# A change to a kernel

A Trainium2 kernel in Tile. Each change is traced through the code before it is run; then its result is given, and at the end why.

## The inputs

From the reference program:

~~~python
kernel_name = 'mk_gnn_ffn_d2_gnn_r16_7f3113'
~~~

The reference program's inputs, by name, type and shape:

~~~text
x: float32 [6250, 256]
src: int32 [106250]
dst: int32 [106250]
edge_attr_64: float32 [106250, 64]
L0_gnn_Wq: float32 [256, 256]
L0_gnn_bq: float32 [256]
L0_gnn_Wk: float32 [256, 256]
L0_gnn_bk: float32 [256]
L0_gnn_Wv: float32 [256, 256]
L0_gnn_bv: float32 [256]
L0_gnn_Wskip: float32 [256, 256]
L0_gnn_bskip: float32 [256]
L0_gnn_Wgate: float32 [1, 768]
L0_gnn_bgate: float32 [1]
L0_gnn_ln_w: float32 [256]
L0_gnn_ln_b: float32 [256]
L0_gnn_prelu_a: float32 []
L0_ffn_W_gat: float32 [256, 16]
L0_ffn_att_src: float32 [4, 4]
L0_ffn_att_dst: float32 [4, 4]
L0_ffn_b_gat: float32 [16]
L0_ffn_ln_gamma: float32 [16]
L0_ffn_ln_beta: float32 [16]
L0_ffn_W1: float32 [4, 256, 512]
L0_ffn_b1: float32 [4, 512]
L0_ffn_W2: float32 [4, 512, 256]
L0_ffn_b2: float32 [4, 256]
L0_ffn_edge_index: int32 [2, 65536]
L1_gnn_W: float32 [256, 256]
L1_gnn_W_e: float32 [64, 256]
L1_gnn_att_src: float32 [8, 32]
L1_gnn_att_dst: float32 [8, 32]
L1_gnn_att_edge: float32 [8, 32]
L1_gnn_bias: float32 [256]
L1_gnn_gamma: float32 [256]
L1_gnn_beta: float32 [256]
L1_ffn_Wr: float32 [256, 8]
L1_ffn_br: float32 [8]
L1_ffn_W1: float32 [8, 256, 256]
L1_ffn_b1: float32 [8, 256]
L1_ffn_g1: float32 [8, 256]
L1_ffn_be1: float32 [8, 256]
L1_ffn_m1: float32 [8, 256]
L1_ffn_v1: float32 [8, 256]
L1_ffn_W2: float32 [8, 256, 256]
L1_ffn_b2: float32 [8, 256]
L1_ffn_g2: float32 [8, 256]
L1_ffn_be2: float32 [8, 256]
L1_ffn_m2: float32 [8, 256]
L1_ffn_v2: float32 [8, 256]
L1_ffn_Wo: float32 [8, 256, 256]
L1_ffn_bo: float32 [8, 256]
~~~

## The kernel

This version passes the check below. Parts that the changes do not touch are left out, as marked.

~~~python
from contextlib import ExitStack
import concourse.bass as bass
import concourse.tile as tile
from concourse import mybir
FT = mybir.dt.float32
FR = mybir.dt.float32r
BF = mybir.dt.bfloat16
I32 = mybir.dt.int32
AF = mybir.ActivationFunctionType
OP = mybir.AluOpType
AX = mybir.AxisListType.X
SP = mybir.EngineType.SP
N, F, E = 6250, 256, 106250
W = 125
NW = N // W
# ... lines 16 to 18 left out
SA = 18
# ... lines 20 to 27 left out
class Net:
    def __init__(self, tc, I, O):
        self.tc, self.nc, self.I, self.O = tc, tc.nc, I, O
# ... lines 31 to 182 left out
    def window_tiles(self, pool, name, nw, S, first):
        D = type("Win", (), {})()
        D.S, D.nw = S, nw
# ... lines 186 to 195 left out
    def windows(self, D, tp, edges, G):
        nc = self.nc
        nw, S, row, first = D.nw, D.S, D.row, D.first is not None
# ... lines 199 to 209 left out
        for g0 in range(0, nw, G):
# ... lines 211 to 226 left out
            for j, at in ((0, 0), (1, S + 1)):
                nc.vector.tensor_tensor(D.fl[:, g0:g0 + n, j], d[:, :, 1:S + 1],
                                        d[:, :, at:at + 1].to_broadcast([128, n, S]), op=OP.not_equal)
# ... lines 230 to 243 left out
        nc, psum = self.nc, self.psum
# ... lines 245 to 324 left out
    def windows_a(self, tp):
        yield from self.unsorted_edges(tp)
        D = self.winA
# ... lines 328 to 330 left out
    def windows_b(self, tp):
# ... lines 332 to 336 left out
        D = self.winB
# ... lines 338 to 340 left out
        nc, S, psum = self.nc, D.S, self.psum
# ... lines 342 to 384 left out
        nc, S = self.nc, D.S
        oh = pool.tile([128, W, SA], BF, name="oh", tag="oh", bufs=2)
# ... lines 387 to 400 left out
    def any_edges(self, name, edges, tiles, H, V, table, logits, values, scale=1.0, init=None):
# ... lines 402 to 490 left out
        nc, tc, I = self.nc, self.tc, self.I
        self.qv = self.dram("qv", [N, 512])
        G = 5
# ... lines 494 to 573 left out
        nc, I = self.nc, self.I
# ... lines 575 to 595 left out
    def layer_a(self, side, anyorder=False):
        nc, tc, I = self.nc, self.tc, self.I
        D, S, H, GS = self.winA, SA, 4, 3
        NGR = S // GS
        es = ExitStack()
        pool = es.enter_context(tc.tile_pool(name="la", bufs=1))
# ... lines 602 to 604 left out
        def gather(w, g):
            t = pool.tile([128, GS, 516], FT, name="G", tag="G", bufs=12)
            St[w].setdefault("G", []).append(t)
            for s in range(GS):
                nc.gpsimd.indirect_dma_start(
                    out=t[:, s, 0:512], out_offset=None, in_=self.qv,
                    in_offset=bass.IndirectOffsetOnAxis(ap=D.src[:, w, g * GS + s:g * GS + s + 1], axis=0))
        def pre(w):
            st = St[w]
            oh, oht, steps = self.one_hot(pool, D, w, FR)
            st["oht"], st["oh"] = oht, oh
            def ks1():
                k2 = st["k2"]
                nc.vector.tensor_tensor(k2[:, 1], st["psk"][:, 0:256], k2[:, 0].bitcast(FT), op=OP.subtract)
            return [ks_load(w), lambda: ks0(w), ks1] + steps
# ... lines 620 to 646 left out
        def kexp(w, s):
            st = St[w]
            p = self.psum.tile([128, 2, F], FT, name="ps_kx", tag="kx", bufs=3)
            st["kx", s] = p
            for i in range(2):
                for j in (1, 0):
                    nc.tensor.matmul(p[:, i], st["oht"][:, s + i], st["k2"][:, j], start=j == 1, stop=j == 0)
        def qk(w, s):
# ... lines 655 to 660 left out
            q = st["G"][s // GS][:, s % GS]
# ... lines 662 to 666 left out
        def soft(w):
            st = St[w]
            sa, s0, s1, s2 = self.soft(pool, D, w, st["L"], H, 0.125)
            def s3():
                yield from s2()
                for g in range(NGR):
                    nc.scalar.activation(st["G"][g][:, :, 512:516], st["L"][:, :, g * GS:(g + 1) * GS].rearrange("p h s -> p s h"),
                                         AF.Exp, scale=0.125)
            return [sa, s0, s1, s3]
        def scale(w, g):
            G = St[w]["G"][g]
            v = G[:, :, 256:448].rearrange("p s (h d) -> p s h d", h=3)
            nc.vector.tensor_tensor(v, v, G[:, :, 512:515].unsqueeze(3).to_broadcast([128, GS, 3, 64]), op=OP.mult)
            for a in range(GS):
                nc.scalar.activation(G[:, a, 448:512], G[:, a, 448:512], AF.Copy, scale=G[:, a, 515:516])
        def agg(w, s):
# ... lines 683 to 685 left out
            nc.tensor.matmul(st["acc"], st["ohf", s // 6][:, s % 6], st["G"][s // GS][:, s % GS, 256:516], start=s == 0, stop=s == S - 1)
# ... lines 687 to 736 left out
                yield
                nc.vector.scalar_tensor_tensor(t, t, nm[:, 1:2], A.lb, op0=OP.mult, op1=OP.add)
                rn = pool.tile([W, F], FT, name="rn", tag="rn")
                nc.scalar.activation(rn, t, AF.Relu, scale=-1.0)
                yield
                nc.vector.scalar_tensor_tensor(t, t, 0.0, st["xr"], op0=OP.max, op1=OP.add)
                st["t"], st["rn"] = t, rn
            def p4():
                x1 = pool.tile([W, F], FT, name="x1", tag="x1")
                s = pool.tile([W, 1], FT, name="x1s", tag="x1s")
                nc.vector.scalar_tensor_tensor(x1, st["rn"], A.nal, st["t"], op0=OP.mult, op1=OP.add, accum_out=s)
                nc.sync.dma_start(self.x1[w * W:(w + 1) * W], x1)
                yield
                st["nm"] = center(x1, s, "pb")
                st["x1"] = x1
            def p5():
                nm = st["nm"]
                nc.vector.reciprocal(nm[:, 1:2], nm[:, 1:2])
                yield
                nc.vector.tensor_tensor(nm[:, 0:1], nm[:, 0:1], nm[:, 1:2], op=OP.mult)
                xn = pool.tile([W, F], FT, name="xn2", tag="xn2")
                nc.scalar.activation(xn, st["x1"], AF.Identity, bias=nm[:, 0:1], scale=nm[:, 1:2])
                st["xn"] = xn
            def p6():
                p = self.psum.tile([128, 2, W], FT, name="ps_x", tag="misc")
                for c in range(2):
                    nc.tensor.transpose(p[:, c], st["xn"][:, 128 * c:128 * c + 128], self.ident[:W, :W])
                xt = pool.tile([128, 2, W], FT, name="xtB", tag="xtB", bufs=2)
                nc.scalar.activation(xt, p, AF.Copy)
                nc.sync.dma_start(self.xnB[w], xt)
                st["xt"] = xt
            def p7():
                ph = self.psum.tile([W, 24], FT, name="ps_h", tag="misc")
                for c in range(2):
                    nc.tensor.matmul(ph, st["xt"][:, c], A.wx[:, c], start=c == 0, stop=c == 1)
                st["ph"] = ph
            def p8():
                nc.vector.tensor_copy(self.hB[:, w], st["ph"])
                nc.sync.dma_start(self.tabB[w * W:(w + 1) * W], self.hB[:, w, 0:20])
                St[w] = None
            return [p0, p1, p2, p3, p4, p5, p6, p7, p8]
        if anyorder:
            kd = self.dram("anyAk", [N, F])
            sd = self.dram("anyAs", [N, F])
            for w in range(NW):
                ks_load(w)()
                p = ks_product(w)
                t = pool.tile([W, 512], FT, name="kst", tag="kst")
                nc.scalar.activation(t, p, AF.Copy)
                nc.sync.dma_start(kd[w * W:(w + 1) * W], t[:, 0:F])
                nc.sync.dma_start(sd[w * W:(w + 1) * W], t[:, F:512])
            def logits(tp, g, dst, t, L, rows):
                k = rows("kr", kd, dst, F)
                for h in range(H):
                    jk = tp.tile([128, 64], FT, name="jk", tag="jk")
                    nc.vector.scalar_tensor_tensor(jk, g[:, 64 * h:64 * h + 64], 1.0, k[:, 64 * h:64 * h + 64],
                                                   op0=OP.mult, op1=OP.mult, accum_out=L[:, h:h + 1])
            _, ac = self.any_edges("anyA", I["ed"], -(-E // 128), H, F, self.qv, logits, lambda g: g[:, 256:512], 0.125)
            for w in range(NW):
                acc = pool.tile([W, 260], FT, name="acs", tag="acs")
                nc.sync.dma_start(acc, ac[w * W:(w + 1) * W])
                sk = pool.tile([W, F], FT, name="skip", tag="skip", bufs=3)
                nc.sync.dma_start(sk, sd[w * W:(w + 1) * W])
                St[w].update(acc=acc, skip=sk)
                for f in post(w):
                    self.all_of(f)
            for _ in side:
                pass
            es.close()
            return
        for g in range(NGR):
            gather(0, g)
        for f in pre(0):
            f()
        kexp(0, 0)
        kexp(0, 2)
        P = [post(w) for w in range(NW)]
        for w in range(NW + 3):
            on, last, nxt = w < NW, 1 <= w <= NW, w + 1 < NW
            plan = [[] for _ in range(S)]
# ... lines 817 to 852 stand in the diff
        wx = pool.tile([128, 2, 24], FT, name="wx")
        nc.sync.dma_start(wx[:, :, 0:16], I["W_gat"].rearrange("(c p) n -> p c n", p=128))
        for j, n in ((16, "att_s"), (20, "att_d")):
            a = pool.tile([128, 16], FT, name="wx" + n)
            self.bcast_row(a, I[n], 16, 128)
            t = pool.tile([128, 2, 16], FT, name="wxt" + n)
            nc.vector.tensor_tensor(t, wx[:, :, 0:16], a.unsqueeze(1).to_broadcast([128, 2, 16]), op=OP.mult)
            nc.vector.tensor_reduce(wx[:, :, j:j + 4], t.rearrange("p c (h e) -> p c h e", h=4), op=OP.add, axis=AX)
        return wx
    def experts_b(self, pool, wp):
        nc, I = self.nc, self.I
        w1 = wp.tile([128, 4, 2, 512], FT, name="ew1")
        nc.sync.dma_start(w1, I["B_W1"].rearrange("e (c p) n -> p e c n", p=128))
        w2 = wp.tile([128, 4, 4, F], FT, name="ew2")
        nc.sync.dma_start(w2, I["B_W2"].rearrange("e (c p) n -> p e c n", p=128))
        b1 = wp.tile([128, 4, 4], FT, name="eb1")
        nc.sync.dma_start(b1, I["B_b1"].rearrange("e (c p) -> p e c", p=128))
        b2 = self.bias_rows("eb2", I["B_b2"], 4 * F, wp)
        yield 0
        for g0 in range(0, NW, 4):
            n = min(4, NW - g0)
            xT = pool.tile([128, 4, 2, W], FT, name="xTB", tag="xTB", bufs=2)
            nc.sync.dma_start(xT[:, :n], self.xnB[g0:g0 + n].rearrange("n p c k -> p n c k"))
            for e in range(4):
                hT = pool.tile([128, 4, 4, W], FT, name="hT", tag="hT", bufs=2)
                for m in range(4):
                    p = self.psum.tile([128, 4, W], FT, name="ps_e1", tag="mm", bufs=2)
                    for c in range(2):
                        nc.tensor.matmul(p[:, :n], w1[:, e, c, 128 * m:128 * m + 128], xT[:, :n, c],
                                         start=c == 0, stop=c == 1)
                    nc.scalar.activation(hT[:, m, :n], p[:, :n], AF.Gelu, bias=b1[:, e, m:m + 1])
                    yield g0
                for t in range(n):
                    p = self.psum.tile([W, F], FT, name="ps_e2", tag="mm", bufs=2)
                    nc.tensor.matmul(p, self.onesb[:, :W], b2[:, e * F:(e + 1) * F], start=True, stop=False)
                    for m in range(4):
                        nc.tensor.matmul(p, hT[:, m, t], w2[:, e, m], start=False, stop=m == 3)
                    y = pool.tile([W, F], FT, name="ye", tag="ye", bufs=3)
                    nc.scalar.activation(y, p, AF.Copy)
                    nc.sync.dma_start(self.yB[(g0 + t) * W:(g0 + t + 1) * W, e], y)
                    yield g0 + (t + 1 if e == 3 else 0)
        while True:
            yield NW
    def layer_c_weights(self, pool):
        nc, I = self.nc, self.I
        wc = pool.tile([128, 2, 272], FT, name="wc")
        nc.sync.dma_start(wc[:, :, 0:F], I["C_W"].rearrange("(c p) n -> p c n", p=128))
        for j, n in ((256, "C_as"), (264, "C_ad")):
            a = pool.tile([128, F], FT, name="wc" + n)
            self.bcast_row(a, I[n], F, 128)
            t = pool.tile([128, 2, F], FT, name="wct" + n)
            nc.vector.tensor_tensor(t, wc[:, :, 0:F], a.unsqueeze(1).to_broadcast([128, 2, F]), op=OP.mult)
            nc.vector.tensor_reduce(wc[:, :, j:j + 8], t.rearrange("p c (h e) -> p c h e", h=8), op=OP.add, axis=AX)
        return wc
    def layer_b(self, side, anyorder=False):
        nc, tc, I = self.nc, self.tc, self.I
        D, S, H = self.winB, SB, 4
        es = ExitStack()
        pool = es.enter_context(tc.tile_pool(name="lb", bufs=2))
        wp = es.enter_context(tc.tile_pool(name="lbw", bufs=1))
        ex = self.experts_b(pool, wp)
        next(ex)
        wc = self.layer_c_weights(wp)
        rows = {}
        for n, k in (("b_gat", 16), ("B_g", 16), ("B_b", 16)):
            rows[n] = wp.tile([W, k], FT, name="r" + n)
            self.bcast_row(rows[n], I[n], k)
        tri = wp.tile([W, 4, 4], FT, name="tri")
        nc.gpsimd.memset(tri, 1.0)
        nc.gpsimd.affine_select(tri, tri, pattern=[[1, 4], [-1, 4]], base=0, channel_multiplier=0,
                                compare_op=OP.is_gt, fill=0.0)
        zero = wp.tile([W, 25], FT, name="zag")
        nc.vector.memset(zero, 0.0)
        es_all = wp.tile([W, NW, 4], FT, name="esa")
        nc.vector.tensor_tensor(es_all, self.hB[:, :, 16:20], self.hB[:, :, 20:24], op=OP.add)
        nc.vector.scalar_tensor_tensor(es_all, es_all, 0.2, es_all, op0=OP.mult, op1=OP.max)
        ad = wp.tile([W, NW, 8], FT, name="ada")
        nc.vector.tensor_copy(ad[:, :, 0:4], self.hB[:, :, 20:24])
        nc.vector.tensor_copy(ad[:, :, 4:8], es_all)
        ad3 = wp.tile([W, NW, 3, 8], BF, name="ad3")
        self.split3(wp, ad, ad3[:, :, 0], ad3[:, :, 1], ad3[:, :, 2], [W, NW, 8], "ad3s")
        St = [dict() for _ in range(NW)]
        def gather(w):
# ... lines 936 to 955 left out
                nc.vector.tensor_tensor(L[:, :, 0:S], st["G"][:, :, 16:20].rearrange("p s h -> p h s"), a8[:, 0:4], op=OP.add)
# ... lines 957 to 1086 left out
        gather(0)
        i = 0
        while wq:
# ... lines 1090 to 1092 left out
            if i + 1 < NB:
                bg.insert(2, lambda i=i: gather(i + 1))
# ... lines 1095 to 1109 left out
        nc, I = self.nc, self.I
# ... lines 1111 to 1143 left out
        nc, I = self.nc, self.I
# ... lines 1145 to 1166 left out
            nc.vector.tensor_tensor(t, t, v["be"], op=OP.add)
# ... lines 1168 to 1198 left out
    def layer_c(self, anyorder=False):
        nc, tc, I = self.nc, self.tc, self.I
        D, S, H, GS = self.winA, SA, 8, 3
        NGR = S // GS
# ... lines 1203 to 1219 left out
        def gather(w, g):
            t = pool.tile([128, GS, 264], FT, name="GC", tag="GC", bufs=12)
            St[w].setdefault("G", []).append(t)
            for s in range(GS):
                nc.gpsimd.indirect_dma_start(
                    out=t[:, s], out_offset=None, in_=self.tabC,
                    in_offset=bass.IndirectOffsetOnAxis(ap=D.src[:, w, g * GS + s:g * GS + s + 1], axis=0))
        def pre(w):
            st = St[w]
            oh, oht, steps = self.one_hot(pool, D, w)
            st["oh"] = oh
            def ad():
                p = self.psum.tile([128, S, 24], FT, name="ps_ad", tag="kx", bufs=3)
                for s in range(S):
                    nc.tensor.matmul(p[:, s], oht[:, s], ad3[:, w].rearrange("p j c -> p (j c)"), start=True, stop=True)
                a8 = pool.tile([128, 8, S], FT, name="a8", tag="a8", bufs=2)
                nc.vector.tensor_reduce(a8, p.rearrange("p s (j c) -> p c s j", j=3), op=OP.add, axis=AX)
                L = pool.tile([128, H, S + 1], FT, name="L", tag="L", bufs=2)
                nc.vector.memset(L[:, :, S:S + 1], -BIG)
                ae = pool.tile([128, H, S], FT, name="ae", tag="ae", bufs=2)
                v = nc.values_load(D.row[0:1, w:w + 1], engines=[SP], min_val=0, max_val=E,
                                   skip_runtime_bounds_check_because="a count of edges, clamped by its making")
                nc.sync.dma_start(ae, ap_of(self.aeT, v, [[S, 128], [EP, 8], [1, S]]))
                nc.vector.tensor_tensor(L[:, :, 0:S], ae, a8, op=OP.add)
                st["L"] = L
            return steps + [ad]
        def logits(w, g):
            st = St[w]
            L = st["L"][:, :, g * GS:(g + 1) * GS]
            nc.vector.tensor_tensor(L, L, st["G"][g][:, :, 256:264].rearrange("p s h -> p h s"), op=OP.add)
# ... lines 1250 to 1252 left out
        def agg(w):
# ... lines 1254 to 1258 left out
            def s3():
                self.all_of(s2)
                for g in range(NGR):
                    nc.scalar.activation(st["G"][g][:, :, 256:264], st["L"][:, :, g * GS:(g + 1) * GS].rearrange("p h s -> p s h"), AF.Exp)
# ... lines 1263 to 1268 left out
            def scale(g):
                def f():
                    v = st["G"][g][:, :, 0:256].rearrange("p s (h d) -> p s h d", h=H)
                    nc.vector.tensor_tensor(v, v, st["G"][g][:, :, 256:264].unsqueeze(3).to_broadcast([128, GS, H, 32]),
# ... lines 1273 to 1275 left out
                    for s in range(GS):
                        n = g * GS + s
# ... lines 1278 to 1364 left out
        for g in range(NGR):
            gather(0, g)
        next(ex)
        for f in pre(0):
            f()
        per = 2
        for w in range(NW + 2):
            plan = [[] for _ in range(S)]
            def at(s, f, *a):
                plan[s].append((f, a))
            if 1 <= w <= NW:
                for s, f in zip((0, 0, 2, 2, 4, 6, 8, 8, 10, 12, 14, 16), agg(w - 1)):
                    at(s, f)
            if w >= 2:
                for s, f in zip((1, 5, 9), post(w - 2)):
                    at(s, f)
            if w + 1 < NW:
                for s, f in zip((9, 11, 12, 13, 15), pre(w + 1)):
                    at(s, f)
                for s, g in zip((7, 9, 11, 13, 15, 17), range(NGR)):
                    at(s, gather, w + 1, g)
            if w < NW:
                for g in range(NGR):
                    at(3 * g, logits, w, g)
# ... lines 1389 to 1401 left out
            self.psum = es.enter_context(tc.tile_pool(name="psum", bufs=1, space=bass.MemoryType.PSUM))
# ... lines 1403 to 1494 left out
    I = {k: nc.dram_tensor(f"in_{k}", a.shape, mybir.dt.from_np(a.dtype), kind="ExternalInput").ap()
         for k, a in arrays.items()}
# ... lines 1497 to 1501 left out
~~~

## The check

Each version is built for the chip and then run in the instruction-level simulator with its race detector on. The run must end, and the outputs must be finite and agree with the reference within bounds. A version can fail by a data race, a semaphore race, a deadlock, NaN or inf, wrong values, a read of memory that it has not written, or a refusal by the build. The simulator fills memory that was never written with NaN and refuses most reads of bytes that still belong to an earlier tile. Tile gives a tile its slot at its first write; tiles of one tag take their slots in the order in which the code first writes them, while other ready work may be reordered; a deadlock over slots is found when the kernel is built.

## Change 1, to the kernel above

~~~diff
--- before.py
+++ after.py
@@ -817,36 +817,37 @@
             def at(s, f, *a):
                 plan[s].append((f, a))
             if 3 <= w:
-                for s, f in zip((5, 6, 7), P[w - 3][6:]):
+                for s, f in zip((4, 6, 9), P[w - 3][6:]):
                     at(s, f)
             if 2 <= w < NW + 2:
-                for s, f in zip((0, 1, 5, 8, 12, 15), P[w - 2]):
+                for s, f in zip((1, 2, 6, 10, 13, 16), P[w - 2]):
                     at(s, f)
             if last:
                 for s, f in zip((0, 2, 3), St[w - 1]["soft"][1:]):
                     at(s, f)
-                for s, c in ((1, 0), (4, 1), (9, 2)):
+                for s, c in ((1, 0), (4, 1), (7, 2)):
                     at(s, cast, w - 1, c)
                 for g in range(NGR):
                     at(5 + 2 * g, scale, w - 1, g)
                     for j in range(GS):
-                        at(5 + 2 * g + (j > 0), agg, w - 1, GS * g + j)
+                        at(min(7 + 2 * g + (j > 0), 17), agg, w - 1, GS * g + j)
             if nxt:
-                for s, f in zip((0, 2, 6, 9, 11, 13, 15), pre(w + 1)):
+                for s, f in zip((0, 2, 5, 8, 10, 12, 14), pre(w + 1)):
                     at(s, f)
                 for g in range(NGR):
-                    at(7 + 2 * g if g < 5 else 17, gather, w + 1, g)
+                    at(min(9 + 2 * g, 17), gather, w + 1, g)
             if on:
                 at(16, lambda: St[w]["soft"][0]())
             for s in range(S):
-                if on and s % 2 == 0 and s + 4 < S:
-                    kexp(w, s + 4)
+                if s % 2 == 0:
+                    if s + 4 < S:
+                        if on:
+                            kexp(w, s + 4)
+                    elif nxt:
+                        kexp(w + 1, s + 4 - S)
                 self.weave(qk(w, s) if on else [], plan[s])
                 if s % 6 == 3:
                     next(side, None)
-            if nxt:
-                kexp(w + 1, 0)
-                kexp(w + 1, 2)
         es.close()
     def router_weights(self, pool):
         nc, I = self.nc, self.I
~~~

### Trace

1. The hunk, in order.
 - P[w-3][6:] moves from 5,6,7 to 4,6,9 (p6, p7, p8: `ps_x` and `ps_h` of tag "misc", `xtB`, `hB`, `St[w] = None`).
 - P[w-2] moves from 0,1,5,8,12,15 to 1,2,6,10,13,16 (p0 to p5: `acc`, skip, `rn`, `x1`, `nm`, `xn2`).
 - The third cast moves from 9 to 7 (`ohf`).
 - agg moves from 5+2g+(j>0) to min(7+2g+(j>0),17) (`acc`, G).
 - pre(w+1) moves from 0,2,6,9,11,13,15 to 0,2,5,8,10,12,14 (k2, psk, oh, oht).
 - gather moves to min(9+2g,17) (tag "G", 12 slots).
 - kexp(w+1,0) and (w+1,2) move from after the s loop to s=14 and s=16 (tag "kx", 3 banks).

2. kexp index coverage. For w=0, the prologue gives pairs 0 and 2. s=0,2,...,12 give kexp(0,4) to kexp(0,16). s=14 gives kexp(1, 14+4-18=0) and s=16 gives kexp(1,2). Window 1 then starts at kexp(1,4). For w=NW-1=49, `nxt` is false, so the last pairs are 4 to 16 and nothing reaches window 50. For w=50 to 52, `on` and `nxt` are both false. Each pair is made exactly once.

3. Does "kx" with three banks still suffice? One p is [128,2,256] fp32, 2048 bytes, one bank. At s=14 the live pairs are (w,14), (w,16) and (w+1,0). The new one takes the slot of (w,12), whose readers qk(w,12) and qk(w,13) are woven at s=12 and 13. At s=16, (w+1,2) takes the slot of (w,14), read at 14 and 15. At s=0 of the next trip, (w+1,4) takes the slot of (w,16), read at 16 and 17. First writes stay in the order of use, and no slot needs a later reader of its own chain.

4. What does kexp(w+1,0) read? `st["oht"]` is set when `pre(w+1)` is called while the plan is built, so the name exists. `st["k2"]` comes from ks0 at s=2, and its second half from ks1 at s=5, both before s=14. With `for j in (1, 0)` both halves are present.

5. Are the oht slices written by then? kexp runs before `self.weave` of the same s, so the pre step at s=14 comes after kexp(w+1,0). pre has three ks steps plus the steps of `one_hot`. Layer C zips `steps + [ad]` with five places, and `ad` reads all of oht, so `one_hot` has at least four steps to finish oht, matching the seven places here. At s=14 steps 0, 1 and 2 of `one_hot` are done (8, 10, 12) and step 3 is not. kexp(w+1,0) reads oht slices 0 and 1 only; kexp(w+1,2) at s=16 reads 2 and 3, with every step done. The body of `one_hot` is left out. The fault would exist only if slices 0 or 1 were produced by the final step. Four steps over 18 slices, and the sixes in `st["ohf", s // 6]`, fit one build and three groups of six, in which slices 0 and 1 are written at s=10. No printed line shows the opposite, but this place stays the least closed.

6. Do scale, cast and agg keep their order? scale(g) is at 5,7,9,11,13,15; agg of g is at 7/8, 9/10, 11/12, 13/14, 15/16, 17/17. Every agg follows its scale. Cast 0 (s=1) serves agg 0 to 5 from s=7; cast 1 (s=4) serves 6 to 11 from s=11; cast 2 (s=7) serves 12 to 17 from s=15. Within s=17 the three aggs are appended as 15, 16, 17, so start and stop stay first and last.

7. The third cast now comes before agg 0 to 5 have been traced. If `ohf` had only two slots, cast 2 would need the slot of cast 0, read until s=10. Those aggs need cast 0, scaled G and `acc`, nothing from cast 2, so the wait would be a delay and not a cycle unless something they need is held behind cast 2 on its engine. The bufs of `ohf` are left out. Cast 2 also reads oh(w-1), and oh(w+1) takes that slot (bufs=2) at `one_hot`'s first step, s=8 at the earliest; cast 2 at 7 precedes it.

8. Do G's 12 slots hold? Each window takes six, so gather(w+1,g) takes the slot of G(w-1,g). Gathers stand at 9,11,13,15,17,17; the last aggs of those groups at 8,10,12,14,16,17. At s=17 the agg entries are appended before the `nxt` block, so they precede both gathers. qk(w+1,0) needs G(w+1,0), gathered at 9 of the earlier trip, and qk(w+1,15) needs group 5, gathered at 17. The readers wait on tracked DMA completion.

9. Does `acc` survive until read? agg(w-2,17) is at s=17 of trip w-1. p0 to p2 of w-2 are at 1, 2, 6 of trip w, and agg(w-1,0), which restarts an accumulation, is at 7. Formerly p2 and the first agg shared s=5 with p2 first, and p3 at 8 came after it. The new order leaves the same parts of post ahead of the restart. A part reading `acc` holds its own tile, so a late reader would delay the new group, or close a cycle if it is held behind it, and not mix sums.

10. Skip and psk. ks0(w+1) at s=2 follows p1(w-2), which now also stands at 2 but is appended earlier. If skip is a three-slot ring as in the any-order path, its write may wait on post(w-2), which depends only on window w-2. ks1 at 5 shortens the life of psk.

11. The tail of post. p5(w-3) writes `xn2` at 16, p6 reads it at 4 of the next trip, and the next p5 is at 16. `xtB` is made at 4 and read at 6. `ps_h` now lives from 6 to 9, across the `one_hot` step at 8. If "misc" had one slot, a transpose into it there would wait for p8's `tensor_copy`, which needs only `ps_h`. `St[w] = None` at 9 concerns window w-3, whose aggs and p7 are over.

12. Edges. w=1 runs no post; w=2 runs P[0] first; w=3 adds P[0][6:]; w=52 runs P[49][6:]. `rn`, `t` and `x1` pass from p3 (10) to p4 (13) to p5 (16), inside one trip, with no other window writing them. No dtype, operand or tile size changes, so the build meets no new operand rule or space demand.

13. Weighing. Indices, G slots, kx banks, casts and post all close on printed lines or on independence of the waits. The riskiest new access is kexp(w+1,0) reading oht before the last `one_hot` step; `st["oht"][:, s + i]` limits it to slices 0 and 1, three steps having run. A failure there would be a read of unwritten memory. The forecast is a pass.

Verdict before the run: it passes the check (chance of passing: 84 in 100).

### Result

The version passed the check.

## Why change 1 passed

A near version deadlocked:

~~~text
DeadlockException: Deadlock detected!
Tile oh_3086 (needed by I-3291, InstTensorTensor from kernel.py::390) is waiting for a slot of tag 'oh' (without tag= or offset=, a tile's tag is its name) of pool 'la' (bufs=2); all of that tag's slots are held by oh_2384, oh_2694.
Tile ps_kx_3321 (needed by I-3322, InstMatmult from kernel.py::653) is waiting for a slot of tag 'kx' of pool 'psum' (bufs=3); all of that tag's slots are held by ps_kx_3212, ps_kx_3240, ps_kx_3278.
[cut]
~~~

From that version to this one:

~~~diff
--- before.py
+++ after.py
@@ -826,5 +826,5 @@
                 for s, f in zip((0, 2, 3), St[w - 1]["soft"][1:]):
                     at(s, f)
-                for s, c in ((1, 0), (4, 1), (10, 2)):
+                for s, c in ((1, 0), (4, 1), (7, 2)):
                     at(s, cast, w - 1, c)
                 for g in range(NGR):
~~~

The tight place is tag "oh": `oh = pool.tile([128, W, SA], BF, name="oh", tag="oh", bufs=2)`. The tile of window w+1 needs the slot of window w-1, and the third cast, `cast, w - 1, c`, reads that older tile (cast's body is left out). After the change the `one_hot` steps stand at 8, 10, 12 and 14. The cast at 7 is therefore written before any of them, so the old tile's last reader precedes the new tile's first write.

The near version had `(10, 2)`. Its message has `oh_3086` waiting at an InstTensorTensor while `oh_2384` and `oh_2694` hold both slots, which fits a first write at 8 and a cast at 10. The only line that differs is that cast position. The full cycle is cut from the message; the `kx` wait is likely a consequence, since `kexp` and its readers sit behind the stalled work.

The deciding rule comes from the message, the stated slot behaviour and the kernel's `tc.manual_schedule()`, which holds each engine to the written order: a tile takes its slot at its first write, so with two slots the reader of the tile two windows back must not wait behind that write, which it cannot do when it is written before it. In the kernel before the change the cast stood at 9 with the first `one_hot` step also at 9, and it was appended first.

On a chip. No chip run of this version is shown, and a pass in the simulator leaves that open.

The trace in hindsight. The forecast was right. Step 7 decided it: "cast 2 at 7 precedes it" names the tile, the two slots and the order that the near version broke. One inference, in step 5, is false: the five places for `steps + [ad]` in layer C, where `ad` must run, show that `one_hot` has at most four steps, not "at least four". The forecast did not hang on it, because fewer steps would only finish `oht` sooner. Recounted: the places 8, 10, 12, 14; aggs of group 0 at 7 and 8; kexp slots in step 3. The pass settles the doubts about slices 0 and 1 in step 5, about slots of "misc" in step 11 and of skip in step 10, for this build. Step 5 rested on the left-out `one_hot` body. Step 7's claim that a short `ohf` would give "a delay and not a cycle" named its exception but did not check it on ACT: `scale`'s activation at 7, which aggs 3 to 5 need, is written behind cast 2.

To carry over. When steps of a software-pipelined plan under `tc.manual_schedule()` move, compare for each tag with two slots and one tile a window the place of the last reader of the window w-1 tile with the place where window w+1 first writes that tag; the reader should be written first, since one that waits behind that write closes a cycle.
